# A change to a kernel

A Trainium2 kernel in Tile. Each change is traced through the code before it is run; then its result is given, and at the end why.

## The reference

~~~python
import numpy as np
import jax
import jax.numpy as jnp
def _softmax(x, axis=-1):
    return jax.nn.softmax(x, axis=axis)
def _gelu(x):
    return jax.nn.gelu(x, approximate=True)
def _silu(x):
    return jax.nn.silu(x)
def _sigmoid(x):
    return jax.nn.sigmoid(x)
def _layernorm(x, axis=-1, eps=1e-05):
    m = jnp.mean(x, axis=axis, keepdims=True)
    v = jnp.var(x, axis=axis, keepdims=True)
    return (x - m) / jnp.sqrt(v + eps)
def _scatter_add(tgt, idx, src, axis=0):
    return tgt.at[idx].add(src)
def _segment_sum(src, seg, n):
    return jax.ops.segment_sum(src, seg, n)
kernel_name = 'mk_cond_resid_d1_seqx_r4_d36b50'
def setup_inputs(seed: int=0):
    np.random.seed(seed)
    _w = jnp.asarray
    def _rec_inputs():
        import jax
        import jax.numpy as jnp
        _rk = jax.random.key(seed)
        x = -0.0005207 + 1.001 * jax.random.normal(jax.random.fold_in(_rk, 1), (8, 512, 256), jnp.float32)
        _lenS = 512 - jax.random.randint(jax.random.fold_in(_rk, 7), (8,), 0, max(1, 512 // 4) + 1, jnp.int32)
        _lenS2 = 512 - jax.random.randint(jax.random.fold_in(_rk, 8), (8,), 0, max(1, 512 // 4) + 1, jnp.int32)
        fside_Bx8_0 = jax.random.uniform(jax.random.fold_in(_rk, 11), (8, 8), jnp.float32, 0.0, 0.556406)
        condB_sharedgateprob = jax.random.uniform(jax.random.fold_in(_rk, 12), (8,), jnp.float32, 0.0, 0.794948)
        return (x, fside_Bx8_0, condB_sharedgateprob)
    x, fside_Bx8_0, condB_sharedgateprob = _rec_inputs()
    def _L0_cond_setup():
        import jax, jax.numpy as jnp
        import numpy as np
        E, B, S, D, F = (8, 2, 256, 256, 1024)
        key = jax.random.key(seed)
        ks = jax.random.split(key, 9)
        sc_d = 1.0 / np.sqrt(D)
        sc_f = 1.0 / np.sqrt(F)
        hidden_states = jax.random.normal(ks[0], (B, S, D), dtype=jnp.float32)
        gating_probs = jax.nn.softmax(jax.random.normal(ks[1], (B, E), dtype=jnp.float32), axis=-1)
        shared_gate_prob = jax.nn.sigmoid(jax.random.normal(ks[2], (B, 1), dtype=jnp.float32))
        Wg = jax.random.normal(ks[3], (E, D, F), dtype=jnp.float32) * sc_d
        Wu = jax.random.normal(ks[4], (E, D, F), dtype=jnp.float32) * sc_d
        Wd = jax.random.normal(ks[5], (E, F, D), dtype=jnp.float32) * sc_f
        Sg = jax.random.normal(ks[6], (D, F), dtype=jnp.float32) * sc_d
        Su = jax.random.normal(ks[7], (D, F), dtype=jnp.float32) * sc_d
        Sd = jax.random.normal(ks[8], (F, D), dtype=jnp.float32) * sc_f
        return {'hidden_states': hidden_states, 'gating_probs': gating_probs, 'shared_gate_prob': shared_gate_prob, 'Wg': Wg, 'Wu': Wu, 'Wd': Wd, 'Sg': Sg, 'Su': Su, 'Sd': Sd}
    _L0_cond_all = _L0_cond_setup()
    _L0_cond_in = {k: v for k, v in _L0_cond_all.items() if k in ('Wg', 'Wu', 'Wd', 'Sg', 'Su', 'Sd')}
    del _L0_cond_all
    return {'x': x, 'fside_Bx8_0': fside_Bx8_0, 'condB_sharedgateprob': condB_sharedgateprob, 'L0_cond_Wg': _L0_cond_in['Wg'], 'L0_cond_Wu': _L0_cond_in['Wu'], 'L0_cond_Wd': _L0_cond_in['Wd'], 'L0_cond_Sg': _L0_cond_in['Sg'], 'L0_cond_Su': _L0_cond_in['Su'], 'L0_cond_Sd': _L0_cond_in['Sd']}
def reference(x, fside_Bx8_0, condB_sharedgateprob, L0_cond_Wg, L0_cond_Wu, L0_cond_Wd, L0_cond_Sg, L0_cond_Su, L0_cond_Sd):
    import jax
    import jax.numpy as jnp
    def _L0_cond_ref(hidden_states, gating_probs, shared_gate_prob, Wg, Wu, Wd, Sg, Su, Sd):
        import jax, jax.numpy as jnp
        import numpy as np
        E, B, S, D, F = (8, 2, 256, 256, 1024)
        h = hidden_states
        g = jnp.einsum('bsd,edf->ebsf', h, Wg)
        u = jnp.einsum('bsd,edf->ebsf', h, Wu)
        expert_outs = jnp.einsum('ebsf,efd->ebsd', jax.nn.silu(g) * u, Wd)
        expert_output = jnp.einsum('be,ebsd->bsd', gating_probs, expert_outs)
        shared = jnp.einsum('bsf,fd->bsd', jax.nn.silu(h @ Sg) * (h @ Su), Sd)
        sg = shared_gate_prob[:, :, None]
        return (1.0 - sg) * expert_output + sg * shared
    x = x + _L0_cond_ref(x, fside_Bx8_0, condB_sharedgateprob[:, None], L0_cond_Wg, L0_cond_Wu, L0_cond_Wd, L0_cond_Sg, L0_cond_Su, L0_cond_Sd)
    return x
~~~

## The kernel

This version passes the check below. Lines that stand in the diff are not repeated here, as marked.

~~~python
from contextlib import ExitStack
import concourse.bass as bass
import concourse.tile as tile
from concourse import mybir
from concourse.bass import ts
from concourse.masks import make_identity
from concourse._compat import with_exitstack
F32 = mybir.dt.float32
AF = mybir.ActivationFunctionType
ALU = mybir.AluOpType
PSUM = bass.MemoryType.PSUM
@with_exitstack
def kernel_body(
    ctx: ExitStack,
    tc: tile.TileContext,
    x: bass.AP,
    gates: bass.AP,
    shared_gate: bass.AP,
    Wg: bass.AP,
    Wu: bass.AP,
    Wd: bass.AP,
    Sg: bass.AP,
    Su: bass.AP,
    Sd: bass.AP,
    out: bass.AP,
):
    nc = tc.nc
    B, S, D = x.shape
    E, _, F = Wg.shape
    P = 128
    NT = S // P
    NE = E + 1
    NI = 4
    GRP = F // (NI * P)
# ... lines 35 to 42 stand in the diff
    upool = ctx.enter_context(tc.tile_pool(name="u", bufs=3))
# ... lines 44 to 57 stand in the diff
    )
    ps_g = ctx.enter_context(tc.tile_pool(name="ps_g", bufs=3, space=PSUM))
    ps_o = ctx.enter_context(tc.tile_pool(name="ps_o", bufs=1, space=PSUM))
    ident = const.tile([P, P], F32, name="ident")
    make_identity(nc, ident)
    gp = nc.gpsimd
    ve = nc.vector
    def weights(e):
        return (Wg[e], Wu[e], Wd[e]) if e < E else (Sg, Su, Sd)
    coef = const.tile([P, NE, B], F32, name="coef")
    gt = const.tile([P, B, E], F32, name="gt")
    sgt = const.tile([P, B], F32, name="sgt")
    def load_gates():
        nc.scalar.dma_start(
            gt.rearrange("p b e -> p (b e)"),
            gates.rearrange("b e -> (b e)").partition_broadcast(P),
        )
        nc.scalar.dma_start(sgt, shared_gate.partition_broadcast(P))
    def make_coef():
        rest = const.tile([P, B], F32, name="rest")
        gp.tensor_scalar(rest, sgt, -1.0, 1.0, ALU.mult, ALU.add)
        for e in range(E):
            gp.tensor_tensor(coef[:, e, :], gt[:, :, e], rest, ALU.mult)
        gp.tensor_copy(coef[:, E, :], sgt)
    scratch = {}
    back = {}
    made = []
# ... lines 85 to 92 stand in the diff
    def turn(bank, blocks):
        for t, block in enumerate(blocks):
            nc.tensor.transpose(bank[:, ts(t, P)], block, ident)
    def load_rows(pool, tag, b):
        rows = []
        for c in range(2):
            t = pool.tile([P, 2, D], F32, tag=tag, name=f"xin{b}_{c}")
            nc.sync.dma_start(
                t, x[b].rearrange("(p t) d -> p t d", t=NT)[:, 2 * c : 2 * c + 2, :]
            )
            rows.append(t)
        return rows
    def turn_x(h, pool, tag, loaded=None):
        rows = loaded or [load_rows(pool, tag, NI * h)]
        for i in range(NI):
            xt = xpool.tile([P, 2, S], F32, tag="x", name=f"x{h}_{i}")
            for n_, k in enumerate((0, 1) if CI[i] == 0.0 else (1, 0)):
                pt, n = new_po(f"ptx{h}_{i}_{k}", h > 0)
                turn(pt, [rows[i][t // 2][:, t % 2, ts(k, P)] for t in range(NT)])
                turned[n] = True
                if k == 1:
                    nc.scalar.copy(xt[:, 1], pt)
                elif CI[i] == 0.0:
                    ve.tensor_copy(xt[:, 0], pt)
                else:
                    ve.scalar_tensor_tensor(
                        xt[:, 0], xt[:, 1], -CI[i], pt, ALU.mult, ALU.add
                    )
                if n_ == 1:
                    xhub[h, i] = xt
# ... lines 123 to 128 stand in the diff
        v, b0, b1 = (
# ... lines 130 to 139 stand in the diff
            scratch[h, p] = dram.tile([P, 3, S], F32, tag=f"xs{h}_{p}", name=f"xs{h}_{p}")
            for k, t in enumerate(tiles):
                nc.sync.dma_start(scratch[h, p][:, k], t)
# ... lines 143 to 168 stand in the diff
            u.store.append((scratch[u.h, p], v, b))
        else:
            nc.sync.dma_start(b, scratch[u.h, p][:, 1:3])
        u.VB[p] = b
    def store_forms(u):
        for to, v, b in u.store:
            nc.sync.dma_start(to[:, 0], v)
            nc.sync.dma_start(to[:, 1:3], b)
        u.store = []
    def touch_banks():
        banks = [
            pool.tile([P, S], F32, tag=tag, name=f"touch{tag}{k}")
            for pool, tag, n in ((ps_g, "g0", 3), (ps_g, "g1", 3), (ps_o, "po0", 1), (ps_o, "po1", 1))
            for k in range(n)
        ]
        zero = zpool.tile([P, 2 * S], mybir.dt.bfloat16, tag="z", name="zero")[:, :S]
        ve.memset(zero, 0.0)
        warm = const.tile([P, 1], F32, name="warm")
        nc.scalar.activation(warm, ident[:, 0:1], AF.Silu)
        for bank in banks:
            nc.tensor.matmul(bank, zero[:, 0:P], zero, start=True, stop=True)
    class Unit:
        pass
    units = []
    for h in range(NH):
        for e in range(NE):
            for g in range(GRP):
                u = Unit()
                u.n, u.h, u.e, u.g = len(units), h, e, g
                u.opens = e == 0 and g == 0
                u.closes = e == NE - 1 and g == GRP - 1
# ... lines 200 to 206 stand in the diff
        for m in range(2):
            nc.sync.dma_start(
                t[:, m],
                weights(u.e)[m][:, ts(NI * u.g + i, P)].rearrange(
                    "(k p) f -> p k f", p=P
# ... lines 212 to 284 stand in the diff
        if m == 0:
            s = spool.tile([P, S], F32, tag="sg", name=f"sg{i}{j}_{u.name}")
            nc.scalar.activation(s, bank, AF.Silu)
# ... lines 288 to 295 stand in the diff
            u.h_[i, j] = t
    def P_step(u, i, m):
        bank = new_bank(u, m, f"c{i}{i}")
        u.bank[i, i, m] = bank
# ... lines 300 to 323 stand in the diff
            bank, u.at[i][:, m], xhub[u.h, i][:, 1],
# ... lines 325 to 354 stand in the diff
        )
        other = new_bank(u, m, f"c{i}{j}")
# ... lines 357 to 365 stand in the diff
            bank, u.W[p][:, r, m], u.VB[p][:, r],
            start=False, stop=True, skip_group_check=True,
        )
# ... lines 369 to 446 stand in the diff
        else:
            pt = ps_g.tile([P, S], F32, tag=f"g{r}", name=f"pto{b}_{r}")
        turn(pt, [block[:, ts(t, P)] for t in range(NT)])
        if h + 1 < NH:
            t = iopool.tile([P, S], F32, tag="to", name=f"to{b}_{r}", bufs=1)
            nc.scalar.copy(t, pt)
            gp.tensor_tensor(xr, t.rearrange("p (t d) -> p t d", t=NT), xr, ALU.add)
# ... lines 454 to 460 stand in the diff
        def differences(p):
            x_difference(u, p)
            w_difference(u, p)
        def sums(p):
            x_sums(u, p)
            w_sums(u, p)
        for p, make in ((0, w_difference), (0, w_sums), (1, w_difference), (1, w_sums)):
            make(u, p)
        if u.n:
            make_at(u, 3)
        w_difference(u, 2)
        ahead = ((0, x_difference), (0, x_sums), (1, x_difference), (1, x_sums), (2, x_difference))
        if u.n:
            for p, make in ahead:
                make(u, p)
        for kind, i in (
            ("Q", 0), ("P", 1), ("P", 2), ("Q", 1), ("Q", 2), ("P", 3), ("R", 0), ("Q", 3),
        ):
            if kind == "P" and i == 3:
                seed(u, 0)
            for m in range(2):
                if kind == "Q":
                    Q_step(u, i, m)
                elif kind == "P":
                    P_step(u, i, m)
# ... lines 486 to 491 stand in the diff
        for p in range(len(PAIRS)):
# ... lines 493 to 507 stand in the diff
                seed(u, p + 1)
            for m in range(2):
                if not last:
                    R1_step(u, p + 1, m)
# ... lines 512 to 534 stand in the diff
        tc.manual_schedule(engines=HAND | {mybir.EngineType.Activation})
    )
    load_gates()
# ... lines 538 to 546 stand in the diff
        P_step(units[0], 0, m)
    make_coef()
    for i in range(NI):
        make_at(units[0], i)
# ... lines 551 to 572 stand in the diff
                    if nG >= 18 and nG % 3 == 0:
                        next(turning, None)
                    if nG in (33, 39, 45):
# ... lines 576 to 594 stand in the diff
            by_hand.close()
# ... lines 596 to 616 stand in the diff
    "fside_Bx8_0",
    "condB_sharedgateprob",
    "L0_cond_Wg",
    "L0_cond_Wu",
    "L0_cond_Wd",
    "L0_cond_Sg",
    "L0_cond_Su",
    "L0_cond_Sd",
]
_OUTS = [((8, 512, 256), "float32")]
def kernel(**inputs):
    import numpy as _np
    import concourse.bacc as _bacc
    import concourse.tile as _tile
    from concourse import mybir as _mybir
    from concourse.bass_utils import run_bass_kernel_spmd as _run
    nc = _bacc.Bacc("TRN2", target_bir_lowering=False, num_devices=1)
    arrays, args = {}, []
    for name in _INS:
        a = _np.ascontiguousarray(inputs[name])
        arrays[f"in_{name}_dram"] = a
        args.append(nc.dram_tensor(f"in_{name}_dram", a.shape, _mybir.dt.from_np(a.dtype), kind="ExternalInput").ap())
    for i, (shape, dtype) in enumerate(_OUTS):
        dt = _mybir.dt.from_np(_np.dtype(dtype))
        args.append(nc.dram_tensor(f"out_{i}_dram", shape, dt, kind="ExternalOutput").ap())
    with _tile.TileContext(nc) as tc:
        kernel_body(tc, *args)
    r = _run(nc, [arrays], core_ids=[0])
    got = tuple(r.results[0][f"out_{i}_dram"] for i in range(len(_OUTS)))
    return got[0]
~~~

## The check

Each version is built for the chip and then run in the instruction-level simulator with its race detector on. The run must end, and the outputs must be finite and agree with the reference within bounds. A version can fail by a data race, a semaphore race, a deadlock, NaN or inf, wrong values, a read of memory that it has not written, or a refusal by the build. The simulator fills memory that was never written with NaN and refuses most reads of bytes that still belong to an earlier tile. Tile gives a tile its slot at its first write; tiles of one tag take their slots in the order in which the code first writes them, while other ready work may be reordered; a deadlock over slots is found when the kernel is built.

## Change 1, to the kernel above

~~~diff
--- before.py
+++ after.py
@@ -35,8 +35,7 @@
     NH = B // NI
     CI = (0.0, 1.0, -1.0, 2.0)
     PAIRS = ((1, 0), (0, 2), (3, 0), (1, 2), (3, 1), (3, 2))
-    FBANK = 3
-    PLAIN = ()
+    OWN = (0, 1, 2, 3, 4, 5)
     const = ctx.enter_context(tc.tile_pool(name="const", bufs=1))
     wpool = ctx.enter_context(tc.tile_pool(name="w", bufs=5))
     atpool = ctx.enter_context(tc.tile_pool(name="at", bufs=3))
@@ -44,14 +43,15 @@
     xpool = ctx.enter_context(tc.tile_pool(name="xp", bufs=4))
     vpool = ctx.enter_context(tc.tile_pool(name="v", bufs=3))
     bpool = ctx.enter_context(tc.tile_pool(name="b", bufs=2))
-    ppool = ctx.enter_context(tc.tile_pool(name="p", bufs=16))
-    hapool = ctx.enter_context(tc.tile_pool(name="ha", bufs=10))
-    hbpool = ctx.enter_context(tc.tile_pool(name="hb", bufs=13))
-    tpool = ctx.enter_context(tc.tile_pool(name="t", bufs=6))
+    ppool = ctx.enter_context(tc.tile_pool(name="p", bufs=6))
+    ddpool = ctx.enter_context(tc.tile_pool(name="dd", bufs=8))
+    hpool = ctx.enter_context(tc.tile_pool(name="h", bufs=12))
+    sumpool = ctx.enter_context(tc.tile_pool(name="sum", bufs=8))
+    tpool = ctx.enter_context(tc.tile_pool(name="t", bufs=2))
     apool = ctx.enter_context(tc.tile_pool(name="ap", bufs=1))
     zpool = ctx.enter_context(tc.tile_pool(name="z", bufs=6))
     spool = ctx.enter_context(tc.tile_pool(name="s", bufs=4))
-    dpool = ctx.enter_context(tc.tile_pool(name="d", bufs=3))
+    dpool = ctx.enter_context(tc.tile_pool(name="d", bufs=2))
     iopool = ctx.enter_context(tc.tile_pool(name="io", bufs=2))
     dram = ctx.enter_context(
         tc.tile_pool(name="dram", bufs=1, space=bass.MemoryType.DRAM)
@@ -85,8 +85,11 @@
     xhub = {}
     turned = [False, False]
     po_next = [0]
+    held = [False, False]
     def new_po(name, turns=False):
         k = po_next[0]
+        if held[k]:
+            k = 1 - k
         if not turns:
             po_next[0] = 1 - k
         return ps_o.tile([P, S], F32, tag=f"po{k}", name=name), k
@@ -123,6 +126,11 @@
                     if len(rows) < NI:
                         rows.append(load_rows(pool, tag, NI * h + i + 1))
                 yield
+    def add_scaled(eng, out_, v, d, B):
+        if d == 1.0:
+            eng.tensor_tensor(out_, v, B, ALU.add)
+        else:
+            ve.scalar_tensor_tensor(out_, B, d, v, ALU.mult, ALU.add)
     def make_forms(h, p):
         i, j = PAIRS[p]
         d = CI[i] - CI[j]
@@ -130,10 +138,8 @@
             zpool.tile([P, S], F32, tag="z", name=f"f{k}{h}_{p}") for k in range(3)
         )
         ve.tensor_sub(v, xhub[h, i][:, 0], xhub[h, j][:, 0])
-        if d != 1.0:
-            nc.scalar.mul(v, v, 1.0 / d)
-        ve.tensor_add(b0, v, xhub[h, j][:, 1])
-        gp.tensor_tensor(b1, v, xhub[h, i][:, 1], ALU.add)
+        add_scaled(ve, b0, v, d, xhub[h, j][:, 1])
+        add_scaled(gp, b1, v, d, xhub[h, i][:, 1])
         made.append((h, p, (v, b0, b1)))
     def store_made():
         for h, p, tiles in made:
@@ -143,26 +149,20 @@
         made.clear()
     def x_difference(u, p):
         i, j = PAIRS[p]
-        if plain(u, p):
-            return
         v = vpool.tile([P, S], F32, tag="v", name=f"v{u.name}_{p}")
         if (u.h, p) not in scratch:
-            d = CI[i] - CI[j]
             ve.tensor_sub(v, xhub[u.h, i][:, 0], xhub[u.h, j][:, 0])
-            if d != 1.0:
-                nc.scalar.mul(v, v, 1.0 / d)
         else:
             nc.sync.dma_start(v, scratch[u.h, p][:, 0])
         u.V[p] = v
     def x_sums(u, p):
         i, j = PAIRS[p]
-        if plain(u, p):
-            return
+        d = CI[i] - CI[j]
         v = u.V[p]
         b = bpool.tile([P, 2, S], F32, tag="b", name=f"b{u.name}_{p}")
         if (u.h, p) not in scratch:
-            ve.tensor_add(b[:, 0], v, xhub[u.h, j][:, 1])
-            gp.tensor_tensor(b[:, 1], v, xhub[u.h, i][:, 1], ALU.add)
+            add_scaled(ve, b[:, 0], v, d, xhub[u.h, j][:, 1])
+            add_scaled(gp, b[:, 1], v, d, xhub[u.h, i][:, 1])
             scratch[u.h, p] = dram.tile(
                 [P, 3, S], F32, tag=f"xs{u.h}_{p}", name=f"xs{u.h}_{p}"
             )
@@ -200,7 +200,9 @@
                 u.name = f"{h}_{e}_{g}"
                 u.raw, u.at, u.U, u.W, u.V, u.VB = {}, {}, {}, {}, {}, {}
                 u.Ps, u.Ds, u.f, u.bank, u.h_ = {}, {}, {}, {}, {}
-                u.wd, u.T, u.sg, u.store = {}, {}, {}, []
+                u.sg, u.rows, u.cols, u.X, u.store = {}, {}, {}, {}, []
+                u.sums = []
+                u.ad, u.Ud, u.Wd = {}, {}, {}
                 units.append(u)
     def load_w(u, i):
         t = wpool.tile([P, 2, 2, P], F32, tag="w", name=f"w{u.name}_{i}")
@@ -212,73 +214,63 @@
                 ),
             )
         u.raw[i] = t
-    def scaled_sum(out_, s, a, b, sub):
-        if s in (1.0, -1.0):
-            if s == 1.0:
-                gp.tensor_tensor(out_, a, b, ALU.subtract if sub else ALU.add)
-            else:
-                assert not sub
-                gp.tensor_tensor(out_, b, a, ALU.subtract)
-        else:
-            nc.scalar.mul(out_, a, s)
-            gp.tensor_tensor(out_, out_, b, ALU.subtract if sub else ALU.add)
     def make_at(u, i):
         raw = u.raw[i]
         if CI[i] == 0.0:
             u.at[i] = raw[:, :, 1]
             return
         t = atpool.tile([P, 2, P], F32, tag="at", name=f"at{u.name}_{i}")
-        if CI[i] == 2.0 and (u.opens or units[u.n - 1].opens):
-            gp.tensor_tensor(t, raw[:, :, 0], raw[:, :, 1], ALU.add)
-            gp.tensor_tensor(t, t, raw[:, :, 0], ALU.add)
-            u.at[i] = t
-            return
-        scaled_sum(t, CI[i], raw[:, :, 0], raw[:, :, 1], False)
+        at_of(t, CI[i], raw[:, :, 0], raw[:, :, 1])
         u.at[i] = t
-    def plain(u, p):
-        return u.n == 0 and p in PLAIN
+    def at_of(t, c, a, A):
+        if c == -1.0:
+            gp.tensor_tensor(t, A, a, ALU.subtract)
+        else:
+            gp.tensor_tensor(t, a, A, ALU.add)
+            if c == 2.0:
+                gp.tensor_tensor(t, t, a, ALU.add)
+    def difference(U, p, at):
+        i, j = PAIRS[p]
+        d = CI[i] - CI[j]
+        gp.tensor_tensor(U, at[i], at[j], ALU.subtract)
+        if d != 1.0:
+            nc.scalar.mul(U, U, 1.0 / d)
     def w_difference(u, p):
-        i, j = PAIRS[p]
-        if plain(u, p):
-            return
         U = upool.tile([P, 2, P], F32, tag="u", name=f"u{u.name}_{p}")
-        gp.tensor_tensor(U, u.at[i], u.at[j], ALU.subtract)
+        difference(U, p, u.at)
         u.U[p] = U
     def w_sums(u, p):
         i, j = PAIRS[p]
-        d = CI[i] - CI[j]
-        if plain(u, p):
-            u.W[p] = []
-            for r, (k, c) in enumerate(((i, CI[j]), (j, CI[i]))):
-                a, A = u.raw[k][:, :, 0], u.raw[k][:, :, 1]
-                if c != 0.0:
-                    t = upool.tile([P, 2, P], F32, tag="u", name=f"m{u.name}_{p}_{r}")
-                    scaled_sum(t, c, a, A, False)
-                    A = t
-                u.W[p].append(A)
-            return
         W = bpool.tile([P, 2, 2, P], F32, tag="wb", name=f"wb{u.name}_{p}")
-        scaled_sum(W[:, 0], -d, u.raw[i][:, :, 0], u.U[p], False)
-        scaled_sum(W[:, 1], d, u.raw[j][:, :, 0], u.U[p], True)
+        gp.tensor_tensor(W[:, 0], u.U[p], u.raw[i][:, :, 0], ALU.subtract)
+        gp.tensor_tensor(W[:, 1], u.raw[j][:, :, 0], u.U[p], ALU.subtract)
         u.W[p] = W
-    def load_d(u, pairs):
-        for I in pairs:
-            t = dpool.tile([P, 2, D], F32, tag="wd", name=f"wd{u.name}_{I}")
-            r0 = (NI * u.g + 2 * I) * P
-            nc.sync.dma_start(
-                t,
-                weights(u.e)[2][r0 : r0 + 2 * P].rearrange("(c p) d -> p c d", p=P),
-            )
-            s = dpool.tile([P, 4, P], F32, tag="sd", name=f"sd{u.name}_{I}")
-            a11, a21 = t[:, 0, 0:P], t[:, 0, P : 2 * P]
-            a12, a22 = t[:, 1, 0:P], t[:, 1, P : 2 * P]
-            gp.tensor_tensor(s[:, 0], a21, a22, ALU.add)
-            gp.tensor_tensor(s[:, 1], s[:, 0], a11, ALU.subtract)
-            gp.tensor_tensor(s[:, 2], a11, a21, ALU.subtract)
-            gp.tensor_tensor(s[:, 3], a12, s[:, 1], ALU.subtract)
-            u.wd[I] = {
-                1: a11, 2: a12, 3: s[:, 3], 4: a22, 5: s[:, 0], 6: s[:, 1], 7: s[:, 2]
-            }
+    def load_d(u):
+        t = dpool.tile([P, NI, D], F32, tag="wd", name=f"wd{u.name}")
+        r0 = NI * u.g * P
+        nc.sync.dma_start(
+            t, weights(u.e)[2][r0 : r0 + NI * P].rearrange("(c p) d -> p c d", p=P)
+        )
+        u.raw_d = t
+    def make_ad(u):
+        t = dpool.tile([P, NI, P], F32, tag="ad", name=f"ad{u.name}")
+        for i in range(NI):
+            a, A = u.raw_d[:, i, 0:P], u.raw_d[:, i, P : 2 * P]
+            if CI[i] != 0.0:
+                at_of(t[:, i], CI[i], a, A)
+                A = t[:, i]
+            u.ad[i] = A
+    def d_forms(u, p):
+        lo, hi = sorted(PAIRS[p])
+        U = upool.tile([P, P], F32, tag="ud", name=f"ud{u.name}_{p}")
+        difference(U, p, u.ad)
+        W = upool.tile([P, 2, P], F32, tag="wd", name=f"wd{u.name}_{p}")
+        gp.tensor_tensor(
+            W, U.unsqueeze(1).to_broadcast([P, 2, P]),
+            u.raw_d[:, lo : hi + 1 : hi - lo, 0:P], ALU.subtract,
+        )
+        u.Ud[p] = U
+        u.Wd[p] = {lo: W[:, 0], hi: W[:, 1]}
     def new_bank(u, m, name):
         return ps_g.tile([P, S], F32, tag=f"g{m}", name=f"{name}{m}_{u.name}")
     def finish(u, m, i, j, bank):
@@ -288,8 +280,7 @@
             u.sg[i, j] = s
         else:
             b = NI * u.h + j
-            pool, tag = (hapool, "ha") if j < 2 else (hbpool, "hb")
-            t = pool.tile([P, S], F32, tag=tag, name=f"h{i}{j}_{u.name}")
+            t = hpool.tile([P, S], F32, tag="h", name=f"h{i}{j}_{u.name}")
             ve.scalar_tensor_tensor(
                 t, u.sg[i, j], coef[:, u.e, b : b + 1], bank, ALU.mult, ALU.mult
             )
@@ -300,24 +291,21 @@
         nc.tensor.matmul(
             bank, u.raw[i][:, m, 0], xhub[u.h, i][:, 0], start=True, stop=True
         )
-        t = ppool.tile([P, S], F32, tag="p", name=f"P{i}{m}_{u.name}")
-        nc.scalar.copy(t, bank)
-        u.Ps[i, m] = t
-        for p in range(FBANK):
-            if max(PAIRS[p]) == i:
-                make_f(u, p, m, bank)
-    def make_f(u, p, m, bank=None):
-        if plain(u, p) or (p, m) in u.f:
-            return
-        i, j = PAIRS[p]
-        f = zpool.tile([P, S], F32, tag="z", name=f"f{i}{j}{m}_{u.name}")
-        if bank is None:
-            gp.tensor_tensor(f, u.Ps[j, m], u.Ps[i, m], ALU.subtract)
-        elif i > j:
-            ve.tensor_sub(f, u.Ps[j, m], bank)
-        else:
-            ve.tensor_sub(f, bank, u.Ps[i, m])
-        u.f[p, m] = f
+        if i < 3:
+            t = ppool.tile([P, S], F32, tag="p", name=f"P{i}{m}_{u.name}")
+            nc.scalar.copy(t, bank)
+            u.Ps[i, m] = t
+        for p, (k, j) in enumerate(PAIRS):
+            if max(k, j) == i:
+                o = u.Ps[min(k, j), m]
+                t = o
+                if i < 3:
+                    t = zpool.tile([P, S], F32, tag="z", name=f"f{k}{j}{m}_{u.name}")
+                if k == i:
+                    ve.tensor_sub(t, o, bank)
+                else:
+                    ve.tensor_sub(t, bank, o)
+                u.f[p, m] = t
     def Q_step(u, i, m):
         bank = u.bank[i, i, m]
         nc.tensor.matmul(
@@ -325,30 +313,16 @@
             start=False, stop=True, skip_group_check=True,
         )
         finish(u, m, i, i, bank)
-        t = ppool.tile([P, S], F32, tag="p", name=f"D{i}{m}_{u.name}")
+        t = ddpool.tile([P, S], F32, tag="dd", name=f"D{i}{m}_{u.name}")
         nc.scalar.copy(t, bank)
         u.Ds[i, m] = t
-    def plain_step(u, p, m, r, k):
-        i, j = PAIRS[p] if r == 0 else PAIRS[p][::-1]
-        if k == 0:
-            u.bank[i, j, m] = new_bank(u, m, f"c{i}{j}")
-        nc.tensor.matmul(
-            u.bank[i, j, m], u.W[p][r][:, m] if k else u.raw[i][:, m, 0],
-            xhub[u.h, j][:, k], start=k == 0, stop=k == 1,
-        )
-        if k:
-            finish(u, m, i, j, u.bank[i, j, m])
     def seed(u, p):
         i, j = PAIRS[p]
-        for m in range(2 if not plain(u, p) else 0):
+        for m in range(2):
             u.bank[j, i, m] = new_bank(u, m, f"c{j}{i}")
             nc.scalar.copy(u.bank[j, i, m], u.f[p, m])
     def R1_step(u, p, m):
         i, j = PAIRS[p]
-        if plain(u, p):
-            for k in range(2):
-                plain_step(u, p, m, 0, k)
-            return
         bank = u.bank[j, i, m]
         nc.tensor.matmul(
             bank, u.U[p][:, m], u.V[p], start=False, stop=True, skip_group_check=True
@@ -357,9 +331,6 @@
         u.bank[i, j, m] = other
         ve.tensor_sub(other, u.Ds[j, m], bank)
     def R_step(u, p, m, r):
-        if plain(u, p):
-            plain_step(u, p, m, 1, r)
-            return
         i, j = PAIRS[p] if r == 0 else PAIRS[p][::-1]
         bank = u.bank[i, j, m]
         nc.tensor.matmul(
@@ -369,78 +340,132 @@
         if r == 1:
             ve.tensor_add(bank, bank, u.Ds[j, m])
         finish(u, m, i, j, bank)
-    def T_sums(u, J, x):
-        for I in range(2):
-            h = {(r, c): u.h_.get((2 * I + r, 2 * J + c)) for r in range(2) for c in range(2)}
-            a, b = {
-                5: (h[0, 1], h[0, 0]), 6: (h[1, 1], u.T.get((J, I, 5))),
-                7: (h[1, 1], h[0, 1]), 4: (h[1, 0], u.T.get((J, I, 6))),
-            }[x]
-            t = tpool.tile([P, S], F32, tag="t", name=f"T{x}_{I}{J}_{u.name}")
-            eng = ve if I == 1 and u.n + 1 == len(units) else gp
-            eng.tensor_tensor(t, a, b, ALU.subtract)
-            u.T[J, I, x] = t
-    def down(u, acc, last):
-        for J in range(2):
-            for n, x in enumerate((1, 5, 2, 6, 3, 7, 4) if last else (1, 5, 3, 2, 6, 7, 4)):
-                ahead = (6, None, 7, 4)[n] if n < 4 else None
-                if ahead:
-                    T_sums(u, J, ahead)
-                if n == 4 and J == 0:
-                    T_sums(u, 1, 5)
-                po, k = new_po(f"po{x}_{J}_{u.name}")
-                opens = (J, x) not in acc
-                seeded = not opens and not turned[k]
-                turned[k] = False
-                if seeded:
-                    nc.scalar.copy(po, acc[J, x])
-                for I in range(2):
-                    b = {
-                        1: u.h_[2 * I, 2 * J], 2: u.h_[2 * I + 1, 2 * J],
-                        3: u.h_[2 * I + 1, 2 * J + 1],
-                    }.get(x)
-                    if b is None:
-                        b = u.T[J, I, x]
-                    first = not seeded and I == 0
-                    nc.tensor.matmul(
-                        po, u.wd[I][x], b,
-                        start=first, stop=True, skip_group_check=not first,
-                    )
-                    if I == 1:
-                        if opens:
-                            acc[J, x] = apool.tile(
-                                [P, S], F32, tag=f"acc{J}{x}", name=f"acc{J}{x}_{u.h}"
-                            )
-                        other = {2: 1, 6: 1, 3: 1, 7: 6, 4: 7}.get(x) if last else None
-                        if not opens and not seeded:
-                            ve.tensor_add(acc[J, x], po, acc[J, x])
-                            if other:
-                                ve.tensor_add(acc[J, x], acc[J, x], acc[J, other])
-                        elif other is None:
-                            nc.scalar.copy(acc[J, x], po)
-                        else:
-                            ve.tensor_add(acc[J, x], po, acc[J, other])
-                        if last and x == 6:
-                            ve.tensor_add(acc[J, 1], acc[J, 6], acc[J, 5])
-                        if last and x == 7:
-                            ve.tensor_add(acc[J, 5], acc[J, 7], acc[J, 5])
-                    yield
-                if last and x in (2, 3, 7, 4):
-                    r, c, i = {2: (0, 0, 2), 3: (0, 1, 3), 7: (1, 1, 5), 4: (1, 0, 4)}[x]
-                    ends.append((u.h, J, r, c, acc[J, i]))
-    BACK = [(J, r, c) for J in range(2) for r, c in ((0, 0), (0, 1), (1, 1), (1, 0))]
+    def h_sums(u, p):
+        i, j = PAIRS[p]
+        u.X[p] = tpool.tile([P, S], F32, tag="t", name=f"X{p}_{u.name}")
+        ve.tensor_sub(u.X[p], u.h_[j, i], u.h_[i, j])
+        for k, l in ((i, j), (j, i)):
+            for which, n in (("rows", k), ("cols", l)):
+                u.sums.append((which, n, (k, l)))
+    def add_sum(u):
+        which, n, at = u.sums.pop(0)
+        sums = getattr(u, which)
+        first = n not in sums
+        if first:
+            sums[n] = sumpool.tile([P, S], F32, tag="sum", name=f"{which}{n}_{u.name}")
+        gp.tensor_tensor(sums[n], u.h_[n, n] if first else sums[n], u.h_[at], ALU.add)
+    def flush_sums(u, which, n):
+        while any(w == which and k == n for w, k, _ in u.sums):
+            add_sum(u)
+    combos = []
+    def down(u, acc):
+        def tile_of(key):
+            acc[key] = apool.tile(
+                [P, S], F32, tag=f"acc{key[0]}{key[1]}", name=f"acc{key[0]}{key[1]}_{u.h}"
+            )
+            return acc[key]
+        def put(key, bank, s):
+            if key not in acc:
+                if s == 1.0:
+                    nc.scalar.copy(tile_of(key), bank)
+                else:
+                    nc.scalar.mul(tile_of(key), bank, s)
+            elif s == 1.0:
+                ve.tensor_add(acc[key], bank, acc[key])
+            elif s == -1.0:
+                ve.tensor_sub(acc[key], acc[key], bank)
+            else:
+                ve.scalar_tensor_tensor(acc[key], bank, s, acc[key], ALU.mult, ALU.add)
+        def carried(key, w, b):
+            po, k = new_po(f"{key[0]}{key[1]}_{u.name}")
+            seeded = key in acc and not turned[k]
+            turned[k] = False
+            if seeded:
+                nc.scalar.copy(po, acc[key])
+            nc.tensor.matmul(
+                po, w, b, start=not seeded, stop=True, skip_group_check=seeded
+            )
+            if seeded:
+                nc.scalar.copy(acc[key], po)
+            else:
+                put(key, po, 1.0)
+        def single(key, w, b):
+            po, k = new_po(f"{key[0]}{key[1]}_{u.name}")
+            turned[k] = False
+            nc.tensor.matmul(po, w, b, start=True, stop=True)
+            return po, k
+        def pair(p):
+            i, j = PAIRS[p]
+            d = CI[i] - CI[j]
+            A, k = single(("r", p), u.Wd[p][i], u.h_[i, j])
+            put(("B", j), A, d)
+            held[k] = True
+            yield
+            if p in OWN:
+                carried(("S", p), u.Wd[p][j], u.h_[j, i])
+            else:
+                o, _ = single(("s", p), u.Wd[p][j], u.h_[j, i])
+                put(("B", i), o, -d)
+                put(("V", p), o, -1.0)
+            yield
+            nc.tensor.matmul(
+                A, u.Ud[p], u.X[p], start=False, stop=True, skip_group_check=True
+            )
+            put(("V", p), A, 1.0)
+            held[k] = False
+            po_next[0] = 1 - k
+            if u.closes:
+                V, b = acc["V", p], (acc["b", i], acc["b", j])
+                if p in OWN:
+                    combos.append((V, -1.0, acc["S", p]))
+                    combos.append((acc["B", i], -d, acc["S", p]))
+                combos.append((b[0], 1.0, V))
+                combos.append((b[1], -1.0, V))
+            yield
+        def ends_of(i):
+            if CI[i] != 0.0:
+                combos.append((acc["B", i], -CI[i], acc["b", i]))
+            combos.append((u.h, i, acc))
+        for p in range(5):
+            yield from pair(p)
+        for what in ("p0", "q0", "p1", "q1", 5, "q2", "p2", "q3", "p3"):
+            if what == 5:
+                yield from pair(5)
+                continue
+            i = int(what[1])
+            if what[0] == "p":
+                flush_sums(u, "rows", i)
+                carried(("b", i), u.raw_d[:, i, 0:P], u.rows[i])
+            else:
+                flush_sums(u, "cols", i)
+                po, _ = single(("q", i), u.ad[i], u.cols[i])
+                put(("B", i), po, 1.0)
+            if u.closes and what in ("q0", "q1", "p2", "p3"):
+                ends_of(i)
+            yield
+    def combine():
+        to, s, what = combos.pop(0)
+        if not isinstance(s, float):
+            h, i, acc = to, s, what
+            for r in (0, 1):
+                ends[h, i, r] = acc["bB"[r], i]
+        elif s in (1.0, -1.0):
+            ve.tensor_tensor(to, to, what, ALU.add if s > 0 else ALU.subtract)
+        else:
+            ve.scalar_tensor_tensor(to, what, s, to, ALU.mult, ALU.add)
+    BACK = [(0, 1), (0, 0), (1, 1), (2, 1), (1, 0), (2, 0), (3, 1), (3, 0)]
     def block_of(a, b, r):
         return a[b].rearrange("(p t) d -> p t d", t=NT)[:, :, ts(r, P)]
-    def load_back(h, J, r, c, pool=None, tag="io"):
-        if (h, J, r, c) not in back:
-            b = NI * h + 2 * J + c
-            xr = (pool or iopool).tile([P, NT, P], F32, tag=tag, name=f"xr{b}_{r}")
-            nc.sync.dma_start(xr, block_of(x, b, r))
-            back[h, J, r, c] = xr
-        return back[h, J, r, c]
-    def turn_back(h, J, r, c, block):
-        b = NI * h + 2 * J + c
-        xr = load_back(h, J, r, c)
+    def load_back(h, i, r, pool=None, tag="io"):
+        if (h, i, r) not in back:
+            xr = (pool or iopool).tile([P, NT, P], F32, tag=tag, name=f"xr{h}_{i}_{r}")
+            nc.sync.dma_start(xr, block_of(x, NI * h + i, r))
+            back[h, i, r] = xr
+        return back[h, i, r]
+    def turn_back(h, i, r):
+        b = NI * h + i
+        block = ends.pop((h, i, r))
+        xr = load_back(h, i, r)
         if h + 1 < NH:
             pt, n = new_po(f"pto{b}_{r}", True)
             turned[n] = True
@@ -454,7 +479,7 @@
         else:
             ve.tensor_add(xr, pt.rearrange("p (t d) -> p t d", t=NT), xr)
         nc.sync.dma_start(block_of(out, b, r), xr)
-        n = BACK.index((J, r, c)) + 1
+        n = BACK.index((i, r)) + 1
         if h + 1 < NH and n < len(BACK):
             load_back(h, *BACK[n])
     def gate_up(u, nxt):
@@ -486,6 +511,8 @@
                     if u.n == 0 and m == 1 and i in (1, 3):
                         for p, make in ahead[:2] if i == 1 else ahead[2:]:
                             make(u, p)
+                    if m == 1 and i == 3:
+                        make_ad(u)
                 else:
                     R1_step(u, 0, m)
                 yield
@@ -493,15 +520,13 @@
             last = p + 1 == len(PAIRS)
             if p + 3 < len(PAIRS):
                 differences(p + 3)
+            d_forms(u, p)
             if nxt is not None:
                 if p >= 2:
                     load_w(nxt, p - 2)
                     if p < 5:
                         make_at(nxt, p - 2)
             store_forms(u)
-            if u.n == 0 and p == 4:
-                for q in PLAIN:
-                    make_forms(0, q)
             if p == 5:
                 store_made()
             if not last:
@@ -512,23 +537,21 @@
                 elif nxt is not None:
                     P_step(nxt, 0, m)
                 yield
-                if p + 2 < len(PAIRS):
-                    make_f(u, p + 2, m)
                 for r in range(2):
                     R_step(u, p, m, r)
-                    if p == 5 and m == 0 and r == 1:
-                        T_sums(u, 0, 5)
-                        load_d(u, (0,))
-                    if m == 1 and r == 1 and p + 2 < len(PAIRS):
-                        sums(p + 2)
+                    if m == 1 and r == 1:
+                        h_sums(u, p)
+                        if p + 2 < len(PAIRS):
+                            sums(p + 2)
                     yield
-    HUB = "GGDGGDGGGGDGGGGDGGDDGGDD"
-    BLOCKS = ("GDGGDGGGD", "GDGGDGGGD", "GDGGDGDGGD", "GDGGDGGGD", "GDGGDGGGD", "GDGGDGDGGD")
-    ORDER = HUB + "".join(BLOCKS)
-    FIRST = "DGGDGGDGG" + "G" * 46
-    ends = []
-    since_close = 0
-    BACK_AT = [7 + 5 * k for k in range(8)]
+    HUB = "GGD" * 8
+    BLOCK = "GGDGGDGGD"
+    ORDER = HUB + BLOCK * 6
+    FIRST = "TGGTGGTGG" + "G" * 16 + BLOCK * 5
+    TAKE = 22
+    ends = {}
+    since_close = 1000
+    BACK_AT = (5, 7, 9, 13, 15, 18, 21, 24)
     HAND = {mybir.EngineType.PE, mybir.EngineType.Pool}
     by_hand = ExitStack()
     by_hand.enter_context(
@@ -538,9 +561,9 @@
     touch_banks()
     loaded = []
     for i in range(NI):
-        loaded.append(load_rows(tpool, "t", i))
+        loaded.append(load_rows(hpool, "h", i))
         load_w(units[0], i)
-    turning = turn_x(0, tpool, "t", loaded)
+    turning = turn_x(0, hpool, "h", loaded)
     for _ in range(2):
         next(turning)
     for m in range(2):
@@ -551,22 +574,21 @@
     behind, acc = iter(()), {}
     for u in units:
         final = u.closes
+        if u.opens and u.h:
+            since_close = 0
         nxt = units[u.n + 1] if u.n + 1 < len(units) else None
         g = gate_up(u, nxt)
         nG = 0
         for what in ORDER if u.n else FIRST:
             if what == "G":
-                if nG == 4 and u.n:
+                if nG == 2:
+                    load_d(u)
+                if nG == TAKE:
                     for _ in behind:
                         pass
-                    pv = units[u.n - 1]
-                    load_d(pv, (1,))
-                    if pv.opens:
+                    if u.opens:
                         acc = {}
-                    behind = down(pv, acc, pv.closes)
-                    if pv.closes:
-                        load_back(pv.h, *BACK[0])
-                        since_close = 0
+                    behind = down(u, acc)
                 if final and nxt is not None:
                     if nG == 18:
                         turning = turn_x(u.h + 1, iopool, "io")
@@ -576,19 +598,23 @@
                         make_forms(u.h + 1, (nG - 33) // 6)
                     if nG in (39, 45, 51):
                         store_made()
+                if nG > TAKE and nG % 2 == 0 and len(u.sums) > 0:
+                    add_sum(u)
+                if nG < TAKE and u.n and units[u.n - 1].sums:
+                    add_sum(units[u.n - 1])
                 next(g)
                 nG += 1
-                if nxt is None and nG in (18, 24, 30, 36, 42):
-                    next(behind, None)
-            elif u.n == 0:
+            elif what == "T":
                 for _ in range(2):
                     next(turning, None)
             else:
+                next(behind, None)
                 since_close += 1
-                if ends and since_close >= BACK_AT[0]:
-                    BACK_AT.pop(0)
-                    turn_back(*ends.pop(0))
-                next(behind, None)
+                for _ in range(2 if nxt is not None else len(combos)):
+                    if combos:
+                        combine()
+                if since_close in BACK_AT:
+                    turn_back(u.h - 1, *BACK[BACK_AT.index(since_close)])
         for _ in g:
             pass
         if u.n == 0:
@@ -596,21 +622,13 @@
             by_hand.enter_context(tc.manual_schedule(engines=HAND))
         for _ in turning:
             pass
-    for _ in behind:
-        pass
-    pv = units[-1]
-    load_d(pv, (1,))
-    step, due = 0, []
     for n, at in enumerate(BACK):
         load_back(NH - 1, *at, *((zpool, "z") if n < 6 else (iopool, "io")))
-    for _ in down(pv, acc, True):
-        step += 1
-        if due and due[0] < step:
-            due.pop(0)
-            turn_back(*ends.pop(0))
-        due += [step + 1] * (len(ends) - len(due))
-    for end in ends:
-        turn_back(*end)
+    for _ in behind:
+        while combos:
+            combine()
+    for i, r in ((0, 0), (0, 1), (1, 0), (1, 1), (2, 0), (2, 1), (3, 0), (3, 1)):
+        turn_back(NH - 1, i, r)
     by_hand.close()
 _INS = [
     "x",
~~~

### Trace

1. The hunks, in order.
   - `FBANK`/`PLAIN` go and `OWN` comes.
   - Pools `p` 16→6, `ha`+`hb`→`h` 12, new `dd` 8 and `sum` 8, `t` 6→2, `d` 3→2.
   - `new_po` gets `held`.
   - `add_scaled` changes the x forms: V is unscaled and B is multiplied by d.
   - Weight forms scale U by 1/d.
   - The down weights become `load_d`, `make_ad`, `d_forms`.
   - `P_step` writes f for i=3 in place over `Ps`; D moves to `dd`.
   - `down` is rewritten over pairs, with `combos`, `ends` and `BACK`.
   - The D/G orders and the tail change.

2. Space. Tiles `[P,S]` take 2048 B. `p`+`ha`+`hb`+`t` was 45 tiles; `p`+`dd`+`h`+`sum`+`t` is 36, so −18432. `d` was 3·(2048+2048), now 2·(4096+2048): equal. `u` gains 3·(512+1024)=4608. `ap` goes from 14 tags to B, b (4 each) and V, S (6 each)=20: +12288. The net is −1536, so space closes. PSUM is unchanged at 8 banks.

3. Gate algebra. Before, U·V with V/d and W0 = U−d·a_i; now U/d with V, and W0 = U−a_i against v+d·B. Each product has d moved from one factor to the other; the second, `raw[j] − U`, scales alike. d=1 skips both scalings. Equal values.

4. Does the in-place f destroy a P still needed? The P order is 0,1,2,3. f of pairs 0, 1, 3 is made at i=1 and i=2. At i=3, pairs 2, 4, 5 overwrite `Ps[0]`, `Ps[1]`, `Ps[2]`, each once and last. The sign is `o − bank` when k==i, else `bank − o`, which is P_j−P_i both ways. `z` holds exactly f0, f1, f3 × 2 = 6; the last leaves at `seed(u,3)` in trip p=2, before `make_forms` at nG 33. `p` holds 6, and the next unit's first P comes at p=5, after `Ps[0]`'s seed for pair 2. Closed.

5. Step counts. `gate_up` yields 16+6·6=52. `ORDER` has 16+36=52 G and 8+18=26 D. `down` yields 5·3+8+3=26. TAKE=22 falls after 11 D, leaving 15. `FIRST` has 6+16+30=52 G and 15 D. So pairs 0–4 run in the unit and the last 11 steps in the next unit's first 11 D, before its TAKE. Pair p's h tiles finish at G20+6p and G21+6p (X too), and its steps follow G23, G25, G27 (+6p). `d_forms(u,p)` runs at G16+6p, after `make_ad` at P3 (G11) and `load_d` at G2. Every operand is written earlier under its name. Three `ud`/`wd` slots cover p, p+1, p+2; pair 5 is read by D7 of the next unit, before its G16.

6. Can `h` with 12 slots deadlock? Eight x rows come first, released by the T turns before G6. Tile order: h00 G1, h11 G7, h22 G9, h33 G15, then two per pair. Sums: one per even nG from 24, then one per G in the next unit. Pair 0's four adds run at G24, 26, 28, 30; pair 2's end at G46; pair 3's at 48, 50, 0', 1'; pair 5's at 6'–9'.
   h00 is free after G28, and tile 12 is needed at G44. Tile 16 (next h00) needs tile 4, free after G26. Tile 20 at G20' needs tile 8, free by G42. Releases precede demands even in strict rotation.
   Sums: the eight tiles are read last at D11, and the next unit's first is written at G24. X with two slots: X5 (G51) needs X3's slot, last read after G45. Flushes cover rows/cols 1 (last at G5', read at D3) and the final unit. No cycle.

7. Held bank. `single` starts bank A; `put(("B", j), A, d)` reads the partial; then `nc.tensor.matmul(A, ..., start=False)` adds U·X. Can another start clear A's bits? `if held[k]: k = 1 - k` sends `carried` and any transposes to the other po bank, and pairs never overlap. The Trainium skill's PSUM page says a matmul without `first_mm` adds where the bit is set; the opening matmul set it and nothing else writes that bank. Reads between are dependencies that Tile tracks. Closed.

8. Seeding. `seeded = key in acc and not turned[k]`: after transposes the bank gets start=True and the accumulator is added on the vector engine; otherwise its last writer was a matmul with bits set. The PSUM page says ScalarE writes do not change bits, so the seed is added to. `touch_banks` covers first use. Vector operands carry at most one PSUM input; Pool touches only SBUF in the new sums and forms.

9. Down algebra. With W_i=U−a_i, V = W_i h_ij + U(h_ji−h_ij) − W_j h_ji = a_j h_ji − a_i h_ij. Then b_i=a_i·rows_i+V and b_j gets −V: both give Σ a_k h_kn. B_n collects at_n·cols_n, +d·W_i h_ij for j, −d·W_j h_ji for i, and finally −c_n b_n; that is Σ(at_k−c_k a_k)h_kn = ΣA_k h_kn. S applied through `combos` matches. `"bB"[r]` maps r=0 to a's columns 0:128. Right values.

10. Are ends complete before being turned? In unit 18: D2 gives end 0, D4 end 1, D9 end 2, D11 end 3, with two combos per D (two left from pair 4 go at D1; pair 5's four at D7 and D8). `BACK_AT` 5, 7, 9, 13, 15, 18, 21, 24 asks (0,1),(0,0),(1,1),(2,1),(1,0),(2,0),(3,1),(3,0), each present. The tuple with integer i takes the `not isinstance(s, float)` branch; scalings are floats.
    New accumulators reuse one-slot tags: B0 at D12 (old read D5), B2 at D15 (D13), B1 at D24 (D9); b0–b3 and B3 in the next unit. All after the old reads.

11. Tail. The last unit's `behind` is driven to its end with combos emptied after each yield; p3's ends are appended before its yield. Eight turn-backs use `ps_g`, whose tiles are finished; residual tiles take six `z` and two `io` slots, idle by then. No later seeded group meets those transposed banks.

12. Weighing. The riskiest access is the reopened A bank across yields, closed by `held`; next is the `h` rotation, closed by the counts in step 6. No printed line gives a fault, so a pass is forecast, with residual doubt over the omitted lines and the builder's acceptance of the broadcast and stepped views.

Verdict before the run: it passes the check (chance of passing: 80 in 100).

### Result

The version passed the check.

## Why change 1 passed

A near version produced NaN or inf:

~~~text
output 0 (8, 512, 256): relative error nan (under 2e-2 is asked for); farthest at (0, 0, 0): nan for -2.841632843017578; 524288 of 1048576 elements are not finite
~~~

From that version to this one:

~~~diff
--- before.py
+++ after.py
@@ -551,5 +551,5 @@
     TAKE = 22
     ends = {}
-    since_close = 100
+    since_close = 1000
     BACK_AT = (5, 7, 9, 13, 15, 18, 21, 24)
     HAND = {mybir.EngineType.PE, mybir.EngineType.Pool}
@@ -575,4 +575,6 @@
     for u in units:
         final = u.closes
+        if u.opens and u.h:
+            since_close = 0
         nxt = units[u.n + 1] if u.n + 1 < len(units) else None
         g = gate_up(u, nxt)
@@ -609,8 +611,7 @@
                 next(behind, None)
                 since_close += 1
-                if combos:
-                    combine()
-                if u.opens and u.h and since_close == 100:
-                    since_close = 1
+                for _ in range(2 if nxt is not None else len(combos)):
+                    if combos:
+                        combine()
                 if since_close in BACK_AT:
                     turn_back(u.h - 1, *BACK[BACK_AT.index(since_close)])
~~~

The place most easily broken is the write-back of the first four batches. In the printed code it happens only through `turn_back(u.h - 1, ...)`, reached when `since_close in BACK_AT`; the tail serves only `NH - 1`.

The line that keeps it right is `if u.opens and u.h:` with `since_close = 0`, placed before the unit's loop. The opening unit of the second half therefore counts its D steps from 1 to 26, which covers 5 through 24. Ends 0, 1, 2 and 3 are ready at D2, D4, D9 and D11, because up to two combos are drained per D. Every request finds its entry.

The near version started at 100, added 1 at each D, and only then tested `since_close == 100`. The first D makes 101, so the test never holds, the counter never enters `BACK_AT`, and no block of the first half is stored. The message fits exactly: 524288 of 1048576 elements is 4 of 8 batches, and (0, 0, 0) is in the first. Output never written stays NaN in the simulator, which is the checker's stated rule; the reset logic comes from the code.

The near version also drained one combo per D. Whether that alone would have broken the order is not run.

On a chip. No chip run of this version is shown, and a pass in the simulator leaves that open.

The trace in hindsight. The forecast was right. Step 10 decided it, with the schedule of ends against `BACK_AT`; its counts hold on recounting. It took D1 as count 1 without quoting `since_close = 0`, the line on which the near version differs, so the main risk was only half closed.

Step 6 is false in one detail: "rows/cols 1 (last at G5', read at D3)". Pair 4 is (3, 1), so its adds are rows 3, cols 1, rows 1, cols 3 at G2' to G5'. The last for index 1 is at G4'; G5' is cols 3. The read at D3 is still later.

The result settles step 12's doubt about the builder's acceptance of the broadcast and stepped views.

To carry over. When stores hang on a counter matching a list, run the counter from its initial value through the increment and the reset test, and confirm that every block of every half is written.
